# A change to a kernel

A Trainium2 kernel in raw Bass. Each change is traced through the code before it is run; then its result is given, and at the end why.

## The inputs

From the reference program:

~~~python
kernel_name = 'mk_macaron_d1_jaxref_r8_3975e0'
_drawn_inputs = setup_inputs
def setup_inputs(seed: int=0):
    np.random.seed(seed)
    _w = jnp.asarray
    def _L0_attn_setup():
        import jax, jax.numpy as jnp
        import numpy as np
        HEADS = 16
        KV_HEADS = 4
        DIM_HEAD = 128
        DIM = 256
        ROPE_BASE = 10000.0
        def rotate_half(t):
            t1, t2 = jnp.split(t, 2, axis=-1)
            return jnp.concatenate((-t2, t1), axis=-1)
        def apply_rotary(t, cos, sin):
            return t * cos + rotate_half(t) * sin
        key = jax.random.key(seed)
        ks = jax.random.split(key, 6)
        b, n = (4, 128)
        s = 1.0 / np.sqrt(DIM)
        x = jax.random.normal(ks[0], (b, n, DIM), dtype=jnp.float32)
        Wq = jax.random.normal(ks[1], (DIM, HEADS * DIM_HEAD), dtype=jnp.float32) * s
        Wk = jax.random.normal(ks[2], (DIM, KV_HEADS * DIM_HEAD), dtype=jnp.float32) * s
        Wv = jax.random.normal(ks[3], (DIM, KV_HEADS * DIM_HEAD), dtype=jnp.float32) * s
        Wo = jax.random.normal(ks[4], (HEADS * DIM_HEAD, DIM), dtype=jnp.float32) * s
        head_scale = 1.0 + 0.02 * jax.random.normal(ks[5], (1, HEADS, 1, 1), dtype=jnp.float32)
        return {'x': x, 'Wq': Wq, 'Wk': Wk, 'Wv': Wv, 'Wo': Wo, 'head_scale': head_scale}
    _L0_attn_in = _L0_attn_setup()
    def _L0_ffn_setup():
        import jax, jax.numpy as jnp
        import numpy as np
        D_MODEL = 256
        D_EXPERT = 1024
        EPS = 1e-08
        def ternary_quant(w):
            scale = jnp.mean(jnp.abs(w)) + EPS
            q = jnp.clip(jnp.round(w / scale), -1.0, 1.0) * scale
            return w + jax.lax.stop_gradient(q - w)
        key = jax.random.key(seed)
        k_x, k_up, k_gate, k_down = jax.random.split(key, 4)
        std_in = 1.0 / np.sqrt(D_MODEL)
        std_exp = 1.0 / np.sqrt(D_EXPERT)
        return {'x': jax.random.normal(k_x, (4, 256, D_MODEL), dtype=jnp.float32), 'W_up': jax.random.normal(k_up, (D_EXPERT, D_MODEL), dtype=jnp.float32) * std_in, 'W_gate': jax.random.normal(k_gate, (D_EXPERT, D_MODEL), dtype=jnp.float32) * std_in, 'W_down': jax.random.normal(k_down, (D_MODEL, D_EXPERT), dtype=jnp.float32) * std_exp}
    _L0_ffn_in = _L0_ffn_setup()
    _d = {'L0_attn_x': _L0_attn_in['x'], 'L0_attn_Wq': _L0_attn_in['Wq'], 'L0_attn_Wk': _L0_attn_in['Wk'], 'L0_attn_Wv': _L0_attn_in['Wv'], 'L0_attn_Wo': _L0_attn_in['Wo'], 'L0_attn_head_scale': _L0_attn_in['head_scale'], 'L0_ffn_W_up': _L0_ffn_in['W_up'], 'L0_ffn_W_gate': _L0_ffn_in['W_gate'], 'L0_ffn_W_down': _L0_ffn_in['W_down']}
    _x0 = _d['L0_attn_x']
    _d['L0_attn_x'] = jax.random.normal(jax.random.fold_in(jax.random.key(seed), 1), (16, 256, 256), dtype=_x0.dtype)
    del _x0
    return _d
def setup_inputs(seed=0):
    import zlib
    import numpy as np
    out = dict(_drawn_inputs(seed))
    spreads = {}
    factors = {}
    for name, (base, spread) in spreads.items():
        noise = np.random.default_rng([zlib.crc32(name.encode()), seed]).standard_normal(out[name].shape)
        drawn = base * np.exp(spread * noise) if base else spread * noise
        out[name] = jnp.asarray(drawn.astype(out[name].dtype))
    for name, factor in factors.items():
        out[name] = (out[name] * factor).astype(out[name].dtype)
    return out
~~~

## The kernel

This version passes the check below. Parts that the changes do not touch are left out, as marked.

~~~python
from contextlib import ExitStack
import numpy as np
import concourse.bass as bass
from concourse import mybir
F32 = mybir.dt.float32
F16 = mybir.dt.float16
BF16 = mybir.dt.bfloat16
ALU = mybir.AluOpType
ACT = mybir.ActivationFunctionType
AX = mybir.AxisListType
BATCH, SEQ, D = 16, 256, 256
HEADS, KV, DH = 16, 4, 128
E = 1024
TOK = BATCH * SEQ
P = 128
DC = D // P
FC = E // P
TILE = 512
TILES = TOK // TILE
SUB = TILE // P
PAIRS = HEADS // 2
STEPS = BATCH * PAIRS
# ... lines 23 to 26 left out
VS = 2.0 ** -8
PS = 2.0 ** 12
HSC = 2.0 ** -5
MASKED = -1e36
def program(nc, x, wq, wk, wv, wo, hscale, wu, wg, wd, cos_t, sin_t, out):
    ctx = ExitStack()
    with ctx:
# ... lines 34 to 37 left out
        def sem(name):
            return ctx.enter_context(nc.semaphore(name))
        X = sb("X", [P, TOK // P * D], F32)
        XH = sb("XH", [P, DC, TOK], F16)
        XL = sb("XL", [P, DC, TOK], F16)
        TU = sb("TU", [P, DC, E], F16)
        TG = sb("TG", [P, DC, E], F16)
        TD = sb("TD", [P, FC, D], F16)
        WQH, WQL = (sb(n, [P, DC, HEADS * DH], F16) for n in ("WQH", "WQL"))
        WKH, WKL = (sb(n, [P, DC, KV * DH], F16) for n in ("WKH", "WKL"))
        WVH, WVL = (sb(n, [P, DC, KV * DH], F16) for n in ("WVH", "WVL"))
        WOH, WOL = (sb(n, [P, HEADS, D], F16) for n in ("WOH", "WOL"))
        ARENA = sb("ARENA", [P, 8192], F32)
        RQ, RO = ARENA[:, 0:4096], ARENA[:, 4096:8192]
        OH = ARENA[:, 0:2048].bitcast(F16)
        OL = ARENA[:, 2048:4096].bitcast(F16)
        XN7 = ARENA[:, 4096:5120].rearrange("p (b n) -> p b n", b=4)
        IDF = sb("IDF", [P, P], F32)
        MASK = sb("MASK", [P, 2 * P], F32)
        SCR = sb("SCR", [P, 9216], F32)
        RU, RG, RD = X[:, 4096:6144], X[:, 6144:8192], SCR[:, 4096:6144]
        RK, RV = SCR[:, 7168:8192], SCR[:, 8192:9216]
        def pieces(lo, hi, dt, b):
            a = SCR[:, lo:hi]
            return (a.bitcast(dt) if dt is not F32 else a).rearrange("p (b n) -> p b n", b=b)
        SG, H32 = pieces(0, 1024, F32, 2), pieces(1024, 2048, F32, 2)
        HH, HL = pieces(2048, 3072, F16, 4), pieces(3072, 4096, F16, 4)
        XN = pieces(6144, 7168, F32, 4)
# ... lines 66 to 75 stand in the diff
        ST = sb("ST", [P, 4, 6], F32)
        MV = sb("MV", [P, 4, 2], F32)
        VE = sb("VE", [P, 4], F32)
        RSTD = sb("RSTD", [P, 4], F32)
        NEGHALF = sb("NEGHALF", [P, 4], F32)
        WARM = sb("WARM", [P, 2], F32)
        HS = sb("HS", [P, HEADS], F32)
        PSUMS = sb("PSUMS", [P, 4], F32)
        FTOT = sb("FTOT", [P, 4], F32)
# ... lines 85 to 102 left out
        NM = sb("NM", [P, 2, 4], F32)
        RS = sb("RS", [P, 2, 4], F32)
        RI = sb("RI", [P, 2, 4], F32)
        bank = [pb(f"bank{i}") for i in range(8)]
        UB, GB, YB, TB = bank[0:2], bank[2:4], bank[4:6], bank[6:8]
        PJ, SBK, OB, WB = bank[0:2], bank[2:4], bank[4], bank[5]
        xin = [sem(f"x_in{i}") for i in range(4)]
        ffn_raw = [sem(f"ffn_raw{i}") for i in range(3)]
        attn_raw, hs_in, tab_in = sem("attn_raw"), sem("hs_in"), sem("tab_in")
        consts = sem("consts_ready")
        neghalf = sem("neghalf_ready")
        f_part = [sem(f"f_partial{i}") for i in range(3)]
        tern = [sem(f"ternary_ready{i}") for i in range(3)]
        f_tot, f_sc, tern_a, less = (sem(n) for n in ("f_total", "f_scales", "tern_first_cmp", "tern_cmp"))
        a_sc_dve = sem("a_scale_steps")
        hs_mul, a_part, a_tot, a_sc = sem("wo_head_scaled"), sem("a_partial"), sem("a_total"), sem("a_scales")
        w_hi, w_ready = sem("w_hi"), sem("attn_weights_ready")
        ln_st, ln_mv, ln_ve, ln_rs, ln_xn, ln_t, ln_xh, ln_xl = (
            sem("ln_" + n) for n in ("stats", "meanvar", "vareps", "rstd", "xn", "turned", "xh", "xl"))
        ff = [{n: sem(f"{n}_{l}") for n in ("u_done", "g_done", "silu_done", "h_done", "hh_done", "hl_done",
                                            "down_done", "y_done", "x_done")} for l in range(2)]
        half_done, out_done = sem("last_sums_half_done"), sem("out_done")
        proj, swap, mul, add, qk_hi, qk_lo, v_hi, v_lo = (
# ... lines 126 to 133 stand in the diff
        ov = out.rearrange("b (t p) d -> p (b t) d", p=P)
        XV = X[:, :].rearrange("p (j d) -> p j d", d=D)
        def wait(eng, s, value):
            if not isinstance(value, int) or value > 0:
                eng.wait_ge(s, value)
        def wait_alone(eng, s, value):
            if not isinstance(value, int):
                value = eng.to_reg(value)
                eng.wait_ge(consts, 5)
# ... lines 143 to 145 left out
        CUTS = [(RQ, WQH, WQL, 1024, 0), (RK, WKH, WKL, 256, 1), (RV, WVH, WVL, 256, 2), (RO, WOH, WOL, 1024, 3)]
# ... lines 147 to 152 left out
        def quarter(i, q):
            raw, t = ((RU, TU), (RG, TG), (RD, TD))[i]
            if i < 2:
                cut = lambda a: a[:, :, q * 256:(q + 1) * 256]
                return cut(raw.rearrange("p (c e) -> p c e", c=DC)), cut(t)
            return raw[:, q * 512:(q + 1) * 512], flat(t)[:, q * 512:(q + 1) * 512]
        def real(b, i, lag):
            return not isinstance(b, int) or 0 <= PAIRS * b + i - lag < STEPS
        def ln_jobs(n):
            if isinstance(n, int) and n == 0:
                return [(-1, 3, 5, 1, 1)]
            if isinstance(n, int) and n == TILES - 1:
                return [(4, 5, 6, 2 * n, n - 1)]
            return [(0, 1, 2, 2 * n, n + 1), (4, 5, 6, 2 * n + 1, n - 1)]
        def ends(b):
            return None if isinstance(b, int) and not 0 <= b - 2 < BATCH else b - 2
        def batches(eng, body):
            body(0)
            body(1)
# ... lines 172 to 179 stand in the diff
                body(n)
        block = ctx.enter_context(nc.Block())
        @block.sync
        def _(sp):
            sp.dma_start(XV[:, 0:4, :], xv[:, 0:4, :]).then_inc(xin[0], 16)
            sp.dma_start(RU, wu.rearrange("(c p) e -> p c e", p=P)).then_inc(ffn_raw[0], 16)
            sp.dma_start(RG, wg.rearrange("(c p) e -> p c e", p=P)).then_inc(ffn_raw[1], 16)
            sp.dma_start(RD, wd.rearrange("(c p) d -> p c d", p=P)).then_inc(ffn_raw[2], 16)
            sp.dma_start(XV[:, 4:8, :], xv[:, 4:8, :]).then_inc(xin[1], 16)
            sp.dma_start(XV[:, 8:12, :], xv[:, 8:12, :]).then_inc(xin[2], 16)
            sp.dma_start(RK, wk.rearrange("(c p) e -> p c e", p=P)).then_inc(attn_raw, 16)
            sp.dma_start(RV, wv.rearrange("(c p) e -> p c e", p=P)).then_inc(attn_raw, 16)
            sp.dma_start(RQ, wq.rearrange("(c p) e -> p c e", p=P)).then_inc(attn_raw, 16)
            sp.dma_start(RO, wo.rearrange("(h p) d -> p h d", p=P)).then_inc(attn_raw, 16)
# ... lines 194 to 199 stand in the diff
            for half in range(2):
                j = TOK // P - SUB + 2 * half
                sp.wait_ge(ff[1]["x_done"], j + 2)
                sp.dma_start(ov[:, j:j + 2, :], XV[:, j:j + 2, :]).then_inc(out_done, 16)
            sp.wait_ge(out_done, 16 * (TILES + 1))
        @block.gpsimd
        def _(gp):
            gp.memset(NEGHALF[:, :], -0.5).then_inc(neghalf, 1)
            gp.memset(PMAX[:, :], 0.0).then_inc(consts, 1)
            gp.memset(IDF[:, :], 0.0).then_inc(consts, 1)
            gp.memset(MASK[:, :], 0.0).then_inc(consts, 1)
            gp.wait_ge(consts, 3)
            gp.affine_select(out=IDF[:, :], in_=IDF[:, :], compare_op=ALU.not_equal, fill=1.0, base=0,
                             pattern=[[-1, P]], channel_multiplier=1).then_inc(consts, 1)
            gp.affine_select(out=MASK[:, P:2 * P], in_=MASK[:, P:2 * P], compare_op=ALU.is_ge, fill=MASKED, base=0,
                             pattern=[[-1, P]], channel_multiplier=1).then_inc(consts, 1)
            def rstd(q):
                wait(gp, ln_xn, 4 * q)
                wait_alone(gp, ln_mv, 4 * q + 4)
                gp.tensor_scalar(VE[:, :], MV[:, :, 1], 1.0 / LNS ** 2, EPS / LNS ** 2, ALU.mult, ALU.add).then_inc(ln_ve, 1)
                gp.wait_ge(ln_ve, q + 1)
                gp.tensor_tensor(RSTD[:, :], VE[:, :], NEGHALF[:, :], ALU.pow).then_inc(ln_rs, 1)
            def compare(f):
                for i, q in LESS[f]:
                    gp.wait_ge(f_sc, (1, 4, 6)[i])
                    raw, t = quarter(i, q)
                    gp.tensor_scalar(t, raw, FNEG[:, i:i + 1], None, ALU.is_lt).then_inc(less, 1)
            def ffn(layer, n, jobs):
                s = ff[layer]
                for f in range(FC):
                    gp.wait_ge(s["hh_done"], FC * n + f + 1)
                    gp.tensor_tensor(HL[:, f % 4, :], H32[:, f % 2, :], HH[:, f % 4, :], ALU.subtract).then_inc(s["hl_done"], 1)
# ... lines 232 to 236 left out
                    if layer == 0 and isinstance(n, int) and (n, f) == (2, 6):
                        gp.wait_ge(a_part, 11)
                        gp.partition_all_reduce(AMAX[:, :], PM4[:, :], P, bass.bass_isa.ReduceOp.max).then_inc(a_tot, 1)
                    if layer == 1 and isinstance(n, int) and n == 0 and f == 0:
                        rows_rstd(BATCH - 1)
            def rope_add(r, m):
                wait(gp, qk_lo, r - 1)
                gp.wait_ge(mul, r + 1)
                gp.tensor_tensor(QK[:, m, :], M1[:, m, :], M2[:, m, :], ALU.add).then_inc(add, 1)
            def rope_lo(r, m, hi, lo):
                gp.wait_ge(qk_hi, r + 1)
                gp.tensor_tensor(lo, QK[:, m, :], hi, ALU.subtract).then_inc(qk_lo, 1)
            def rows_rstd(e):
                wait_alone(gp, a_mv, 2 * e + 2)
                gp.tensor_scalar(VE[:, 0:2], MV[:, 0:2, 1], 1.0 / LNS ** 2, EPS / LNS ** 2, ALU.mult, ALU.add).then_inc(a_ve, 1)
                gp.wait_ge(a_ve, e + 1)
                gp.tensor_tensor(RSTD[:, 0:2], VE[:, 0:2], NEGHALF[:, 0:2], ALU.pow).then_inc(a_rs, 1)
            def norm(e, par):
# ... lines 255 to 263 stand in the diff
                    u, t = 2 * b + g, PAIRS * b + i
                    r, m = 5 * u + 1 + k, (5 * g + 1 + k) % 2
                    if real(b, i, 0):
                        if k == 0:
                            if isinstance(b, int) and b + i == 0:
                                gp.wait_ge(ff[0]["down_done"], FC * TILES - 2)
                            rope_add(r - 1, 1 - m)
                        if isinstance(b, int) and b + i == 0:
                            gp.wait_ge(ff[0]["down_done"], FC * TILES)
                        rope_add(r, m)
                    if real(b, i, 2):
                        norm(t - 2, i % 2)
                    if real(b, i, 0):
# ... lines 277 to 279 left out
                    if i == 0 and ends(b) is not None:
                        rows_rstd(ends(b))
                    if isinstance(b, int) and (b, i) == (0, 0):
                        rstd(2 * TILES - 1)
            gp.wait_ge(neghalf, 1)
            rstd(0)
            for i in range(3):
                if i == 2:
                    compare(-1)
                gp.wait_ge(f_part[i], 1)
                gp.partition_all_reduce(FTOT[:, i:i + 1], PSUMS[:, i:i + 1], P, bass.bass_isa.ReduceOp.add).then_inc(f_tot, 1)
# ... lines 291 to 299 left out
        def _(act):
# ... lines 301 to 303 left out
            def ln_hi(q, tile, banks=TB):
                for c in range(DC):
                    act.wait_ge(ln_t, 2 * q + c + 1)
                    act.copy(XH[:, c, bass.ds(tile * TILE, TILE)], banks[c][:, :]).then_inc(ln_xh, 1)
            def ffn(layer, n, jobs):
                s = ff[layer]
                for f in range(FC):
                    j = FC * n + f
                    act.wait_ge(s["u_done"], j + 1)
                    wait(act, s["h_done"], j - 1)
                    act.activation(SG[:, f % 2, :], UB[f % 2][:, :], ACT.Silu, scale=SU16[:, 0:1]).then_inc(s["silu_done"], 1)
                    if layer == 0 and isinstance(n, int) and n + f == 0:
# ... lines 316 to 318 left out
                    wait(act, s["down_done"], j - 3)
                    act.copy(HH[:, f % 4, :], H32[:, f % 2, :]).then_inc(s["hh_done"], 1)
                    for _, _, ft, q, tile in jobs:
                        if f == ft:
                            ln_hi(q, tile)
                    if layer == 0:
                        weights(n, f)
# ... lines 326 to 332 stand in the diff
                    if f == 0:
                        act.wait_ge(hs_in, 16)
                        act.wait_ge(attn_raw, 64)
                    for h in range(2 * f, 2 * f + 2):
                        act.mul(RO[:, h * D:(h + 1) * D], RO[:, h * D:(h + 1) * D], HS[:, h:h + 1]).then_inc(hs_mul, 1)
                if not isinstance(n, int) and f in (1, 3, 4, 5):
                    act.wait_ge(a_sc, 1)
                    raw, hi, _, size, c = CUTS[(1, 3, 4, 5).index(f)]
# ... lines 341 to 347 stand in the diff
            act.activation(flat(TU), RU, ACT.Abs, accum_out=PSUMS[:, 0:1]).then_inc(f_part[0], 1)
            ln_hi(0, 0)
            act.wait_ge(ffn_raw[1], 16)
            act.activation(flat(TG), RG, ACT.Abs, accum_out=PSUMS[:, 1:2]).then_inc(f_part[1], 1)
            act.wait_ge(f_sc, 1)
            for n in range(CUT0):
                ffn(0, n, ln_jobs(n))
            with act.Fori(CUT0, TILES - 1) as n:
                ffn(0, n, ln_jobs(n))
            ffn(0, TILES - 1, ln_jobs(TILES - 1))
            def rope_swap(r, m, bk):
                wait(act, add, r - 1)
                for d, s in ((0, 64), (64, 0)):
                    last = act.copy(M2[d:d + 64, m, :], bk[s:s + 64, :])
                last.then_inc(swap, 1)
            def batch(b):
                for i in range(PAIRS):
                    g, k = divmod(i, 4)
                    u, t = 2 * b + g, PAIRS * b + i
                    if real(b, i, 0):
                        r, m = 5 * u + 1 + k, (5 * g + 1 + k) % 2
                        if k == 0:
                            act.wait_ge(proj, 6 * u + 1)
                            if isinstance(b, int) and b + i == 0:
                                act.wait_ge(ff[0]["hl_done"], FC * TILES - 1)
                            rope_swap(r - 1, 1 - m, PJ[0])
                        act.wait_ge(proj, 6 * u + 2 + k)
                        if isinstance(b, int) and b + i == 0:
                            act.wait_ge(ff[0]["hl_done"], FC * TILES)
                        rope_swap(r, m, PJ[(k + 1) % 2])
                        if isinstance(b, int) and b + i == 0:
# ... lines 379 to 412 stand in the diff
                            wait(act, s_done, 8 * u - 8)
                            act.copy(KH[:, g, :], QK[:, 1 - m, :]).then_inc(qk_hi, 1)
                        act.wait_ge(add, r + 1)
                        wait(act, s_done, 2 * t - 2)
                        act.copy(QH[:, i % 2, :], QK[:, m, :]).then_inc(qk_hi, 1)
                    if isinstance(b, int) and (b, i) == (0, 3):
# ... lines 419 to 422 left out
        def _(pe):
            def turn(q, rows=XN, banks=TB):
                wait(pe, ln_xl, 2 * q)
                for s in range(SUB):
                    pe.wait_ge(ln_xn, 4 * q + s + 1)
                for c in range(DC):
                    for s in range(SUB):
                        last = pe.transpose(banks[c][:, s * P:(s + 1) * P], rows[:, s, c * P:(c + 1) * P], IDF[:, :])
                    last.then_inc(ln_t, 1)
            def up(layer, n, f):
                s = ff[layer]
                j = FC * n + f
                cols = bass.ds(n * TILE, TILE)
# ... lines 436 to 438 left out
                wait(pe, s["silu_done"], j - 1)
                for a, xs in enumerate((XH, XL)):
                    if making and f == 0:
                        pe.wait_ge((ln_xh, ln_xl)[a], 2)
                    for c in range(DC):
                        last = pe.matmul(UB[f % 2][:, :], TU[:, c, f * P:(f + 1) * P], xs[:, c, cols],
                                         start=a + c == 0, stop=a + c == 2)
                last.then_inc(s["u_done"], 1)
                if making:
                    pe.wait_ge(tern[1], f // 2 + 1)
                wait(pe, s["h_done"], j - 1)
                for a, xs in enumerate((XH, XL)):
                    for c in range(DC):
                        last = pe.matmul(GB[f % 2][:, :], TG[:, c, f * P:(f + 1) * P], xs[:, c, cols],
                                         start=a + c == 0, stop=a + c == 2)
                last.then_inc(s["g_done"], 1)
            def down(layer, n, f):
# ... lines 456 to 458 left out
                if f == 0:
                    wait(pe, s["x_done"], SUB * n)
                if isinstance(n, int) and n == 0:
                    if layer == 0 and f % 2 == 0:
                        pe.wait_ge(tern[2], f // 2 + 1)
                    if layer == 1 and f == 0:
                        pe.wait_ge(x2, 2 * BATCH)
                for sub in range(SUB):
                    for a, hs in enumerate((HH, HL)):
                        last = pe.matmul(YB[sub // 2][:, (sub % 2) * D:(sub % 2 + 1) * D], hs[:, f % 4, sub * P:(sub + 1) * P],
                                         TD[:, f, :], start=f == 0 and a == 0 and sub % 2 == 0,
                                         stop=f == FC - 1 and a == 1, skip_group_check=True)
                    if layer == 1 and isinstance(n, int) and (n, f, sub) == (TILES - 1, FC - 1, 1):
                        last.then_inc(half_done, 1)
                last.then_inc(s["down_done"], 1)
            def pairs(dst, lh, ll, rh, rl, n, start, stop):
                todo = [(l, r, c) for l, r in ((lh, rh), (lh, rl), (ll, rh)) for c in range(n)]
                for x, (l, r, c) in enumerate(todo):
                    last = pe.matmul(dst, l(c), r(c), start=start and x == 0, stop=stop and x == len(todo) - 1,
                                     skip_group_check=True)
                return last
            def project_qk(dst, wh, wl, h0, b):
                cols = bass.ds(b * SEQ, SEQ)
                for hh in range(2):
                    w = slice((h0 + hh) * DH, (h0 + hh + 1) * DH)
                    last = pairs(dst[:, hh * SEQ:(hh + 1) * SEQ], lambda c: wh[:, c, w], lambda c: wl[:, c, w],
                                 lambda c: XH[:, c, cols], lambda c: XL[:, c, cols], DC, hh == 0, hh == 1)
                last.then_inc(proj, 1)
# ... lines 487 to 502 left out
            pe.wait_ge(consts, 5)
# ... lines 504 to 508 left out
            with pe.Fori(CUT0, TILES - 1) as n:
# ... lines 510 to 513 left out
            def project_v(dst, b, g):
                for j in range(2):
                    rows = bass.ds(b * SEQ + j * P, P)
                    w = slice(g * 256, g * 256 + 256)
                    last = pairs(dst[:, j * 256:(j + 1) * 256], lambda c: XH[:, c, rows], lambda c: XL[:, c, rows],
                                 lambda c: WVH[:, c, w], lambda c: WVL[:, c, w], DC, j == 0, j == 1)
                last.then_inc(proj, 1)
            def scores(t, i, u):
                pe.wait_ge(qk_lo, 5 * u + i % 4 + 2)
                g, kv = i // 4, i % 4 // 2
                for hh in range(2):
                    wait(pe, ex, 2 * t + hh - 1)
                    bk = SBK[hh]
                    for blk, (lo, hi) in enumerate(BLOCKS):
                        q = [a[:, i % 2, hh * SEQ + blk * P:hh * SEQ + (blk + 1) * P] for a in (QH, QL)]
                        k = [a[:, g, kv * SEQ:kv * SEQ + hi - lo] for a in (KH, KL)]
# ... lines 530 to 566 stand in the diff
                    wait(pe, x2, 2 * (b - 1))
                for h in (2 * i, 2 * i + 1):
                    for j in range(2):
                        rows = slice(h * SEQ + j * P, h * SEQ + (j + 1) * P)
                        last = pairs(WB[:, j * 256:(j + 1) * 256], lambda c: OH[:, rows], lambda c: OL[:, rows],
                                     lambda c: WOH[:, h, :], lambda c: WOL[:, h, :], 1, h == 0 and j == 0, h == HEADS - 1 and j == 1)
                if i == PAIRS - 1:
                    last.then_inc(w_done, 1)
            def batch(b):
                for i in range(PAIRS):
                    g, k = divmod(i, 4)
                    u, t = 2 * b + g, PAIRS * b + i
                    unit = lambda lag: 2 * b + (i - lag) // 4
                    if real(b, i, 0):
                        if k == 0:
                            wait(pe, mul, 5 * u)
                            if not isinstance(b, int) or b + i > 0:
                                project_qk(PJ[0], WKH, WKL, 2 * g, b)
                            wait(pe, v_lo, u)
                        else:
                            pe.wait_ge(mul, 5 * u + k)
                        if isinstance(b, int) and b + i == 0:
                            pe.wait_ge(ff[0]["silu_done"], FC * TILES)
                        project_qk(PJ[(k + 1) % 2], WQH, WQL, 8 * g + 2 * k, b)
                        if isinstance(b, int) and b + i == 0:
                            for f in range(FC - LAG, FC):
# ... lines 593 to 612 stand in the diff
                        output(b, i)
            batches(pe, batch)
            ffn(1, 0, [], False)
            with pe.Fori(1, TILES) as n:
                ffn(1, n, [], True)
            for f in range(FC - LAG, FC):
                down(1, TILES - 1, f)
        @block.vector
        def _(ve):
            def stats(q, tile):
                for s in range(SUB):
                    ve.bn_stats(ST[:, s, :], X[:, bass.ds(tile * (SUB * D) + s * D, D)]).then_inc(ln_st, 1)
# ... lines 625 to 627 left out
            def center(q, tile, rows=XN):
                ve.wait_ge(ln_rs, q + 1)
                wait(ve, ln_t, 2 * q)
                for s in range(SUB):
                    ve.tensor_scalar(rows[:, s, :], X[:, bass.ds(tile * (SUB * D) + s * D, D)], MV[:, s, 0:1],
                                     RSTD[:, s:s + 1], ALU.subtract, ALU.mult).then_inc(ln_xn, 1)
            def ln_lo(q, tile, banks=TB):
                for c in range(DC):
                    cols = bass.ds(tile * TILE, TILE)
                    ve.wait_ge(ln_xh, 2 * q + c + 1)
                    ve.tensor_tensor(XL[:, c, cols], banks[c][:, :], XH[:, c, cols], ALU.subtract).then_inc(ln_xl, 1)
            def residual(layer, tile):
                s = ff[layer]
                last = layer == 1 and isinstance(tile, int) and tile == TILES - 1
# ... lines 642 to 645 left out
                for sub in range(SUB):
                    if last and sub == 2:
                        ve.wait_ge(s["down_done"], FC * TILES)
                    rows = X[:, bass.ds(tile * (SUB * D) + sub * D, D)]
                    ve.scalar_tensor_tensor(rows, YB[sub // 2][:, (sub % 2) * D:(sub % 2 + 1) * D], CY[:, 0:1], rows,
                                            ALU.mult, ALU.add).then_inc(s["x_done"], 1)
            def ffn(layer, n, jobs, prev):
                s = ff[layer]
                for f in range(FC):
# ... lines 655 to 657 left out
                    wait(ve, s["hl_done"], j - 1)
                    ve.scalar_tensor_tensor(H32[:, f % 2, :], SG[:, f % 2, :], CS[:, 0:1], GB[f % 2][:, :],
                                            ALU.mult, ALU.mult).then_inc(s["h_done"], 1)
# ... lines 661 to 678 left out
            def weights(n, f):
# ... lines 680 to 694 left out
                elif f in (2, 4, 5, 6):
                    i = (2, 4, 5, 6).index(f)
                    raw, hi, lo, size, c = CUTS[i]
                    cols = bass.ds((n - CUT0) * size, size)
# ... lines 699 to 701 left out
            def ternary(f):
                for i, q in TERNARY[f]:
# ... lines 704 to 711 left out
                    ve.scalar_tensor_tensor(t, raw, FHALF[:, i:i + 1], t, ALU.is_gt, ALU.subtract).then_inc(tern[i], 1)
# ... lines 713 to 716 left out
            def ternary_scale(i):
# ... lines 718 to 721 left out
                for dst, by in outs:
                    last = ve.tensor_scalar(dst[:, i:i + 1], FTOT[:, i:i + 1], by / (D * E), by * 1e-8, ALU.mult, ALU.add)
                last.then_inc(f_sc, 1)
                ve.wait_ge(f_sc, (1, 4, 6)[i])
                if i == 0:
                    ve.reciprocal(FREC[:, 0:1], FSC[:, 0:1]).then_inc(f_sc, 1)
                    ve.wait_ge(f_sc, 2)
                    ve.tensor_scalar(CS[:, :], FREC[:, 0:1], HSC, None, ALU.mult).then_inc(f_sc, 1)
                if i == 1:
                    ve.tensor_tensor(CY0[:, :], FSC[:, 0:1], FSC[:, 1:2], ALU.mult).then_inc(f_sc, 1)
                    ve.wait_ge(f_sc, 5)
                if i == 2:
                    ve.tensor_tensor(CY[:, :], CY0[:, :], FSC[:, 2:3], ALU.mult).then_inc(f_sc, 1)
                    ve.wait_ge(f_sc, 7)
            def scales():
# ... lines 737 to 741 left out
                ve.tensor_tensor(CW0[:, :], AMG[:, 2:3], AMG[:, 3:4], ALU.mult).then_inc(a_sc_dve, 1)
# ... lines 743 to 745 left out
                ve.tensor_scalar(AFAC[:, :], AREC[:, :], WTOP, None, ALU.mult).then_inc(a_sc, 1)
            ve.wait_ge(xin[0], 16)
            stats(0, 0)
            ve.wait_ge(consts, 5)
# ... lines 750 to 762 left out
            def rope_mul(r, m, bk):
                wait(ve, add, r - 1)
                ve.wait_ge(swap, r + 1)
                two = lambda a: a.rearrange("p (h n) -> p h n", h=2)
                for dst, src, tb in ((M1[:, m, :], bk[:, :], COS), (M2[:, m, :], M2[:, m, :], SIN)):
                    last = ve.tensor_tensor(two(dst), two(src), tb[:, :].unsqueeze(1).to_broadcast([P, 2, SEQ]), ALU.mult)
                last.then_inc(mul, 1)
            def batch(b):
                for i in range(PAIRS):
                    g, k = divmod(i, 4)
                    u, t = 2 * b + g, PAIRS * b + i
                    r, m = 5 * u + 1 + k, (5 * g + 1 + k) % 2
                    if i == 0 and ends(b) is not None:
                        rows_residual(ends(b))
                    if k == 0 and real(b, i, 0):
                        rope_mul(r - 1, 1 - m, PJ[0])
                    if real(b, i, 2):
                        e, par = t - 2, i % 2
                        for hh in range(2):
                            wait_alone(ve, s_done, 2 * e + hh + 1)
                            for blk, (lo, hi) in enumerate(BLOCKS):
                                c = 2 * hh + blk
                                last = ve.tensor_tensor_reduce(SBK[hh][:, lo:hi], SBK[hh][:, lo:hi], MASK[:, 256 - (hi - lo):256],
                                                               SCQ[:, 0:1], 3e38, ALU.add, ALU.min, NM[:, par, c:c + 1])
                            last.then_inc(mx, 1)
                    if real(b, i, 0):
                        rope_mul(r, m, PJ[(k + 1) % 2])
                    if isinstance(b, int) and (b, i) == (0, 0):
                        residual(0, TILES - 1)
                        ve.wait_ge(ff[0]["x_done"], SUB * TILES)
# ... lines 793 to 820 stand in the diff
                        ln_lo(2 * TILES - 1, TILES - 1, YB)
                    if isinstance(b, int) and (b, i) == (0, 2):
                        center(2 * TILES - 1, TILES - 1, XN7)
            def rows_residual(e):
                ve.wait_ge(w_done, e + 1)
                for j in range(2):
                    rows = X[:, bass.ds(e * (2 * D) + j * D, D)]
                    ve.scalar_tensor_tensor(rows, WB[:, j * 256:(j + 1) * 256], CW[:, 0:1], rows, ALU.mult, ALU.add).then_inc(x2, 1)
            def rows_stats(e):
                for j in range(2):
                    wait_alone(ve, x2, 2 * e + j + 1)
                    ve.bn_stats(ST[:, j, :], X[:, bass.ds(e * (2 * D) + j * D, D)]).then_inc(a_st, 1)
                for j in range(2):
                    wait_alone(ve, a_st, 2 * e + j + 1)
                    ve.bn_aggr(MV[:, j, :], ST[:, j, :]).then_inc(a_mv, 1)
            def rows_center(e):
                ve.wait_ge(a_rs, e + 1)
                for j in range(2):
                    ve.tensor_scalar(XN2[:, j, :], X[:, bass.ds(e * (2 * D) + j * D, D)], MV[:, j, 0:1], RSTD[:, j:j + 1],
                                     ALU.subtract, ALU.mult).then_inc(a_xn, 1)
# ... lines 841 to 847 stand in the diff
                if f in (4, 6):
                    for c in range(DC):
                        rows_lo(BATCH - 1, (f - 4) // 2, c)
            batches(ve, batch)
            rows_residual(BATCH - 1)
            rows_stats(BATCH - 1)
            ffn(1, 0, [], False)
            with ve.Fori(1, TILES) as n:
                ffn(1, n, [], True)
            residual(1, TILES - 1)
def rotary_tables():
    inv = (1.0 / np.float32(10000.0) ** (np.arange(0, DH, 2, dtype=np.float32) / np.float32(DH))).astype(np.float32)
    ang = (np.arange(SEQ, dtype=np.float32)[None, :] * inv[:, None]).astype(np.float32)
# ... lines 861 to 863 left out
def kernel(**inputs):
# ... lines 865 to 868 left out
    get = lambda n: np.asarray(inputs[n])
# ... lines 870 to 882 left out
~~~

## The check

Each version is built for the chip and then run in the instruction-level simulator with its race detector on. The run must end, and the outputs must be finite and agree with the reference within bounds. A version can fail by a data race, a semaphore race, a deadlock, NaN or inf, wrong values, a read of memory that it has not written, or a refusal by the build. The simulator fills memory that was never written with NaN and refuses most reads of bytes that still belong to an earlier tile.

## Change 1, to the kernel above

~~~diff
--- before.py
+++ after.py
@@ -66,10 +66,10 @@
         M1, M2, QK = pieces(0, 1024, F32, 2), pieces(1024, 2048, F32, 2), pieces(2048, 3072, F32, 2)
         QH, QL = pieces(3072, 3584, F16, 2), pieces(3584, 4096, F16, 2)
         KH, KL = pieces(4096, 4608, F16, 2), pieces(4608, 5120, F16, 2)
-        VH, VL = pieces(5120, 5376, F16, 2), pieces(5376, 5632, F16, 2)
-        EX = SCR[:, 5632:7168].rearrange("p (b h n) -> p b h n", b=2, h=2)
-        PH = SCR[:, 7168:7936].bitcast(F16).rearrange("p (b h n) -> p b h n", b=2, h=2)
-        PL = SCR[:, 7936:8704].bitcast(F16).rearrange("p (b h n) -> p b h n", b=2, h=2)
+        VH, VL = (ARENA[:, lo:lo + 512].bitcast(F16).rearrange("p (g n) -> p g n", g=2) for lo in (6656, 7168))
+        EX = SCR[:, 5632:7168].rearrange("p (b n) -> p b n", b=2)
+        PR = ARENA[:, 5120:6656].bitcast(F16).rearrange("p (b n) -> p b n", b=2)
+        PT = SCR[:, 7168:8704].bitcast(F16).rearrange("p (b k n) -> p b k n", b=2, k=12)
         XN2 = pieces(8704, 9216, F32, 2)
         COS = sb("COS", [P, 256], F32)
         SIN = sb("SIN", [P, 256], F32)
@@ -126,8 +126,8 @@
             sem(n) for n in ("proj_done", "rope_swapped", "rope_mul", "rope_add", "qk_hi", "qk_lo", "v_hi", "v_lo"))
         s_done, mx, ex, rcp, pn = (
             sem(n) for n in ("scores_done", "max_done", "exp_done", "recip_done", "probs_normed"))
-        pt_t, p_hi, p_lo, o_done, oh, ol = (
-            sem(n) for n in ("probs_turned", "probs_hi", "probs_lo", "o_done", "o_hi", "o_lo"))
+        pt_t, row_t, p_hi, p_lo, o_done, oh, ol = (
+            sem(n) for n in ("probs_turned", "rows_turned", "probs_hi", "probs_lo", "o_done", "o_hi", "o_lo"))
         w_done, x2, a_st, a_mv, a_ve, a_rs, a_xn, a_xh, a_xl = (
             sem("at_" + n) for n in ("wo_done", "x2", "stats", "meanvar", "vareps", "rstd", "xn", "xh", "xl"))
         xv = x.rearrange("b (t p) d -> p (b t) d", p=P)
@@ -172,8 +172,6 @@
             with eng.Fori(2, BATCH) as b:
                 body(b)
             body(BATCH)
-        def turned_rows(j):
-            return 2 * STEPS + 2 * j
         def for_tiles(eng, body):
             body(0)
             with eng.Fori(1, TILES) as n:
@@ -194,6 +192,15 @@
             sp.wait_ge(tern[0], 4)
             sp.wait_ge(tern[1], 4)
             sp.dma_start(XV[:, 12:32, :], xv[:, 12:32, :]).then_inc(xin[3], 16)
+            def turn_probs(e, par):
+                sp.wait_ge(p_lo, e + 1)
+                wait(sp, o_done, e - 1)
+                sp.dma_start_transpose(PT[:, par, :, :], PR[:, par, :]).then_inc(pt_t, 16)
+            for e in range(2):
+                turn_probs(e, e)
+            with sp.Fori(1, STEPS // 2) as m:
+                for par in range(2):
+                    turn_probs(2 * m + par, par)
             with sp.Fori(0, TILES - 1) as n:
                 sp.wait_ge(ff[1]["x_done"], n * SUB + SUB)
                 sp.dma_start(ov[:, bass.ds(n * SUB, SUB), :], XV[:, bass.ds(n * SUB, SUB), :]).then_inc(out_done, 16)
@@ -255,9 +262,9 @@
                 wait_alone(gp, rcp, e + 1)
                 for hh in range(2):
                     for blk, (lo, hi) in enumerate(BLOCKS):
-                        c = 2 * hh + blk
-                        last = gp.tensor_scalar(EX[:, par, hh, lo:hi], EX[:, par, hh, lo:hi], RI[:, par, c:c + 1], PS, ALU.mult, ALU.mult)
-                    last.then_inc(pn, 1)
+                        c, lo, hi = 2 * hh + blk, 384 * hh + lo, 384 * hh + hi
+                        last = gp.tensor_scalar(EX[:, par, lo:hi], EX[:, par, lo:hi], RI[:, par, c:c + 1], PS, ALU.mult, ALU.mult)
+                last.then_inc(pn, 1)
             def batch(b):
                 for i in range(PAIRS):
                     g, k = divmod(i, 4)
@@ -326,7 +333,7 @@
                     if layer == 1 and isinstance(n, int) and n == 0 and f in (3, 5):
                         j = (f - 3) // 2
                         for c in range(DC):
-                            act.wait_ge(pt_t, turned_rows(1 + j) + c + 1)
+                            act.wait_ge(row_t, 4 * (BATCH - 1) + 2 * j + c + 1)
                             rows_hi(BATCH - 1, j, c)
             def weights(n, f):
                 if isinstance(n, int) and n == 1:
@@ -341,7 +348,7 @@
                     cols = bass.ds((n - CUT0) * size, size)
                     act.mul(flat(hi)[:, cols], raw[:, cols], AFAC[:, c:c + 1]).then_inc(w_hi, 1)
             def rows_hi(e, j, c):
-                act.copy(XH[:, c, bass.ds(e * SEQ + j * P, P)], TB[c][:, 384:512]).then_inc(a_xh, 1)
+                act.copy(XH[:, c, bass.ds(e * SEQ + j * P, P)], TB[c][:, 0:P]).then_inc(a_xh, 1)
             act.wait_ge(neghalf, 1)
             act.activation(WARM[:, 0:1], NEGHALF[:, 0:1], ACT.Silu)
             act.wait_ge(ffn_raw[0], 16)
@@ -379,34 +386,32 @@
                             act.activation(WARM[:, 1:2], NEGHALF[:, 0:1], ACT.Exp)
                     if real(b, i, 2):
                         e, par = t - 2, i % 2
-                        wait(act, pt_t, 2 * e - 2)
+                        wait(act, p_lo, e - 1)
                         for hh in range(2):
                             act.wait_ge(mx, 2 * e + hh + 1)
                             for blk, (lo, hi) in enumerate(BLOCKS):
                                 c = 2 * hh + blk
-                                last = act.activation(EX[:, par, hh, lo:hi], SBK[hh][:, lo:hi], ACT.Exp, bias=NM[:, par, c:c + 1],
+                                last = act.activation(EX[:, par, 384 * hh + lo:384 * hh + hi], SBK[hh][:, lo:hi], ACT.Exp, bias=NM[:, par, c:c + 1],
                                                       scale=-1.0, accum_out=RS[:, par, c:c + 1])
                             last.then_inc(ex, 1)
-                    if real(b, i, 4):
-                        e = t - 4
+                    if real(b, i, 5):
+                        e = t - 5
                         act.wait_ge(o_done, e + 1)
-                        h = 2 * ((i - 4) % PAIRS) * SEQ
+                        h = 2 * ((i - 5) % PAIRS) * SEQ
                         act.mul(OH[:, h:h + 2 * SEQ], OB[:, :], 1.0 / PS).then_inc(oh, 1)
                     if k == 3 and real(b, i, 0):
                         act.wait_ge(proj, 6 * u + 6)
-                        wait(act, o_done, 4 * u)
-                        act.mul(VH[:, :, :].rearrange("p j n -> p (j n)"), PJ[1][:, :], VS).then_inc(v_hi, 1)
-                    rows = i in (2, 3) and ends(b) is not None
-                    for hh in range(2):
-                        if real(b, i, 3):
-                            e = t - 3
-                            act.wait_ge(pt_t, 2 * e + hh + 1)
-                            wait(act, o_done, e - 1)
-                            act.copy(PH[:, (i - 3) % 2, hh, :], TB[hh][:, 0:384]).then_inc(p_hi, 1)
-                        elif rows:
-                            act.wait_ge(pt_t, turned_rows(0) + hh + 1)
-                        if rows:
-                            rows_hi(ends(b), i - 2, hh)
+                        wait(act, o_done, 4 * u - 4)
+                        act.mul(VH[:, g, :], PJ[1][:, :], VS).then_inc(v_hi, 1)
+                    if real(b, i, 3):
+                        e, par = t - 3, (i - 3) % 2
+                        act.wait_ge(pn, e + 1)
+                        wait(act, pt_t, 16 * (e - 1))
+                        act.copy(PR[:, par, 0:768], EX[:, par, :]).then_inc(p_hi, 1)
+                    if i in (2, 3) and ends(b) is not None:
+                        for c in range(DC):
+                            act.wait_ge(row_t, 4 * ends(b) + 2 * (i - 2) + c + 1)
+                            rows_hi(ends(b), i - 2, c)
                     if real(b, i, 0):
                         if k == 0:
                             act.wait_ge(add, r)
@@ -530,37 +535,24 @@
                         last = pairs(bk[:, lo:hi], lambda c: q[0], lambda c: q[1], lambda c: k[0], lambda c: k[1], 1, blk == 0, blk == 1)
                     last.then_inc(s_done, 1)
             def values(t, i, u):
-                kv = i % 4 // 2
+                g, kv = i // 4, i % 4 // 2
                 pe.wait_ge(v_lo, u + 1)
                 wait(pe, ol, t)
-                vs = slice(kv * DH, (kv + 1) * DH)
+                pe.wait_ge(pt_t, 16 * t + 16)
+                v = [[a[:, g, (2 * j + kv) * DH:(2 * j + kv + 1) * DH] for j in range(2)] for a in (VH, VL)]
                 for hh in range(2):
-                    pe.wait_ge(p_lo, 2 * t + hh + 1)
-                    ph, pl = PH[:, i % 2, hh, :], PL[:, i % 2, hh, :]
+                    ph, pl = (PT[:, i % 2, b0 + 3 * hh:b0 + 3 * hh + 3, :].rearrange("p k n -> p (k n)") for b0 in (0, 6))
                     o = hh * SEQ
-                    pairs(OB[:, o:o + 256], lambda c: VH[:, 0, vs], lambda c: VL[:, 0, vs],
+                    pairs(OB[:, o:o + 256], lambda c: v[0][0], lambda c: v[1][0],
                           lambda c: ph[:, 0:256], lambda c: pl[:, 0:256], 1, hh == 0, False)
-                    last = pairs(OB[:, o + 128:o + 256], lambda c: VH[:, 1, vs], lambda c: VL[:, 1, vs],
+                    last = pairs(OB[:, o + 128:o + 256], lambda c: v[0][1], lambda c: v[1][1],
                                  lambda c: ph[:, 256:384], lambda c: pl[:, 256:384], 1, False, hh == 1)
                 last.then_inc(o_done, 1)
-            def turn_probs(t, i, e, j):
-                for hh in range(2):
-                    wait(pe, p_lo, 2 * t + hh - 1)
-                    if e is not None and j in (1, 2):
-                        pe.wait_ge(a_xl, 4 * e + 2 * j + hh - 1)
-                    pe.wait_ge(pn, 2 * t + hh + 1)
-                    for blk in range(3):
-                        last = pe.transpose(TB[hh][:, blk * P:(blk + 1) * P], EX[:, i % 2, hh, blk * P:(blk + 1) * P], IDF[:, :])
-                    if e is not None and j in (0, 1):
-                        pe.wait_ge(a_xn, 2 * e + j + 1)
-                        last = pe.transpose(TB[hh][:, 384:512], XN2[:, j, hh * P:(hh + 1) * P], IDF[:, :])
-                    last.then_inc(pt_t, 1)
             def turn_rows(e, j):
-                pe.wait_ge(p_lo, 2 * STEPS)
-                pe.wait_ge(a_xl, 4 * e + 2 * j)
+                wait(pe, a_xl, 4 * e + 2 * j)
                 pe.wait_ge(a_xn, 2 * e + j + 1)
                 for c in range(DC):
-                    pe.transpose(TB[c][:, 384:512], XN2[:, j, c * P:(c + 1) * P], IDF[:, :]).then_inc(pt_t, 1)
+                    pe.transpose(TB[c][:, 0:P], XN2[:, j, c * P:(c + 1) * P], IDF[:, :]).then_inc(row_t, 1)
             def output(b, i):
                 pe.wait_ge(ol, PAIRS * (b - 1) + i + 1)
                 if i == 0:
@@ -593,20 +585,18 @@
                                 down(0, TILES - 1, f)
                     if real(b, i, 2):
                         scores(t - 2, (i - 2) % PAIRS, unit(2))
-                    if isinstance(b, int) and b == BATCH and i in (2, 3):
-                        output(b, 2 * i - 2)
-                        output(b, 2 * i - 1)
-                    if real(b, i, 4):
-                        if isinstance(b, int) and (b, i) == (0, 4):
+                    if isinstance(b, int) and b == BATCH:
+                        for pair in {2: (2, 3), 3: (4,), 4: (5,)}.get(i, ()):
+                            output(b, pair)
+                    if real(b, i, 5):
+                        if isinstance(b, int) and (b, i) == (0, 5):
                             pe.wait_ge(ln_xl, 4 * TILES)
-                        values(t - 4, (i - 4) % PAIRS, unit(4))
+                        values(t - 5, (i - 5) % PAIRS, unit(5))
                     if real(b, i, 0) and k == 3:
                         pe.wait_ge(mul, 5 * u + 4)
                         project_v(PJ[1], b, g)
-                    if real(b, i, 3):
-                        turn_probs(t - 3, (i - 3) % PAIRS, ends(b), i - 2)
-                    elif i == 3 and ends(b) is not None:
-                        turn_rows(ends(b), 1)
+                    if i in (2, 3) and ends(b) is not None:
+                        turn_rows(ends(b), i - 2)
                     if isinstance(b, int) and (b, i) == (0, 3):
                         turn(2 * TILES - 1, XN7, YB)
                     if not isinstance(b, int) or 0 < b < BATCH or b == BATCH and i in (0, 1, 6, 7):
@@ -793,28 +783,25 @@
                         stats(2 * TILES - 1, TILES - 1)
                     if real(b, i, 2):
                         ve.wait_ge(ex, 2 * e + 2)
-                        wait(ve, pn, 2 * e - 2)
+                        wait(ve, pn, e - 1)
                         ve.reciprocal(RI[:, par, :], RS[:, par, :]).then_inc(rcp, 1)
-                    if real(b, i, 4):
-                        ve.wait_ge(oh, t - 3)
-                        h = 2 * ((i - 4) % PAIRS) * SEQ
+                    if real(b, i, 5):
+                        ve.wait_ge(oh, t - 4)
+                        h = 2 * ((i - 5) % PAIRS) * SEQ
                         ve.scalar_tensor_tensor(OL[:, h:h + 2 * SEQ], OB[:, :], 1.0 / PS, OH[:, h:h + 2 * SEQ],
                                                 ALU.mult, ALU.subtract).then_inc(ol, 1)
                     if k == 3 and real(b, i, 0):
                         ve.wait_ge(v_hi, u + 1)
-                        ve.scalar_tensor_tensor(VL[:, :, :].rearrange("p j n -> p (j n)"), PJ[1][:, :], VS,
-                                                VH[:, :, :].rearrange("p j n -> p (j n)"), ALU.mult, ALU.subtract).then_inc(v_lo, 1)
+                        ve.scalar_tensor_tensor(VL[:, g, :], PJ[1][:, :], VS, VH[:, g, :], ALU.mult, ALU.subtract).then_inc(v_lo, 1)
                     if i == 1 and ends(b) is not None:
                         rows_center(ends(b))
-                    for hh in range(2):
-                        if i in (2, 3) and ends(b) is not None:
-                            ve.wait_ge(a_xh, 4 * ends(b) + 2 * (i - 2) + hh + 1)
-                        if real(b, i, 3):
-                            ve.wait_ge(p_hi, 2 * (t - 3) + hh + 1)
-                            par = (i - 3) % 2
-                            ve.tensor_tensor(PL[:, par, hh, :], TB[hh][:, 0:384], PH[:, par, hh, :], ALU.subtract).then_inc(p_lo, 1)
-                        if i in (2, 3) and ends(b) is not None:
-                            rows_lo(ends(b), i - 2, hh)
+                    if real(b, i, 3):
+                        ve.wait_ge(p_hi, t - 2)
+                        par = (i - 3) % 2
+                        ve.tensor_tensor(PR[:, par, 768:1536], EX[:, par, :], PR[:, par, 0:768], ALU.subtract).then_inc(p_lo, 1)
+                    if i in (2, 3) and ends(b) is not None:
+                        for c in range(DC):
+                            rows_lo(ends(b), i - 2, c)
                     if i == 0 and ends(b) is not None:
                         rows_stats(ends(b))
                     if isinstance(b, int) and (b, i) == (0, 3):
@@ -841,7 +828,7 @@
             def rows_lo(e, j, c):
                 cols = bass.ds(e * SEQ + j * P, P)
                 ve.wait_ge(a_xh, 4 * e + 2 * j + c + 1)
-                ve.tensor_tensor(XL[:, c, cols], TB[c][:, 384:512], XH[:, c, cols], ALU.subtract).then_inc(a_xl, 1)
+                ve.tensor_tensor(XL[:, c, cols], TB[c][:, 0:P], XH[:, c, cols], ALU.subtract).then_inc(a_xl, 1)
             def last_rows(f):
                 if f == 1:
                     rows_center(BATCH - 1)
~~~

### Trace

1. Hunks in order.
 - Layout: `VH, VL` move to `ARENA` 6656:7168 and 7168:7680. `EX` is flattened. `PR` is new at `ARENA` 5120:6656, and `PT` is new at `SCR` 7168:8704.
 - Semaphores: `row_t` is added, and `turned_rows` is removed.
 - SP: a `turn_probs` DMA transpose increments `pt_t` by 16, 128 times.
 - gpsimd: `norm` increments `pn` once per pair.
 - ACT: `rows_hi` reads `TB[c][:, 0:P]`, the `EX` write waits on `p_lo`, the O lag goes 4→5, V is stored by `g`, and the high part goes to `PR`.
 - PE: `values` reads `PT`, `turn_probs` is gone, `turn_rows` stands alone, and the tail outputs are re-spaced.
 - DVE: the low part goes to `PR`, and the lags and `rows_lo` are adapted.

2. Shapes. `PR` has 1536 F32 words, so 3072 F16 and 1536 per parity: 768 high, 768 low. `PT` has 3072 F16 = 2·12·128. `VH` has 512 words, so 1024 F16 and 512 per `g`, which matches a `PJ[1]` of 512 columns. Column `j*256 + kv*128` equals `(2*j+kv)*DH`. `EX` gives 768 per parity, and head `hh` starts at 384·hh. Everything fits inside existing tensors.

3. Transposed layout. The high blocks are 0..5 and the low blocks 6..11. `values` takes `b0 + 3*hh` for b0 in (0, 6), three blocks each. The first two meet key block 0 and the third key block 1, as the old `TB` columns 0:256 and 256:384 did. The source is 2-byte SBUF with 128 partitions, issued from SP, with an SBUF destination. Those points satisfy the Trainium skill's DMA transpose constraints (page "DMA: Bandwidth & Descriptors"). The exact block order of the call is not shown; `[p, k, n]` is the natural one.

4. Does `PR` or `VH` overwrite live raw Wo in `RO`? Both are written by ACT from slot (0,3). `v_hi` waits on `proj` 6, and PE reached that behind `mul`, which DVE raised after its weight cuts. ACT's own cuts come before DVE's, which wait for `w_hi`. `XN7` ends at 5120, where `PR` begins. `PT` over `RK, RV` is written only after `p_lo`, also behind the DVE cuts. No overlap in time.

5. `EX` reuse. ACT writes pair e after `wait(act, p_lo, e - 1)`, which covers the low cut of e-2. The high copy of e-2 came before that low cut, which waited for `p_hi`. The norm of e-2 preceded `act.wait_ge(pn, e + 1)` for that pair. `RI` waits `pn` ≥ e-1, meaning norm e-2 is finished; `pn` is now one per pair, so the count fits.

6. `PR` reuse. High e waits `pt_t` ≥ 16(e-1), meant as transposes 0..e-2 finished. Low e waits `p_hi` ≥ t-2 = e+1. `PT` reuse: DMA e waits `o_done` ≥ e-1, so values 0..e-2 are finished. The intended thresholds are arithmetically right.

7. `VH[:, g]` for unit u waits `o_done` ≥ 4u-4. The last reader of unit u-2 is pair 4(u-2)+3 = 4u-5, giving count 4u-4. That exactly releases the slot. `VL` follows through `v_hi`.

8. Deadlock? In slot t PE's values(t-5) needs DMA t-5, whose `p_lo` comes from DVE in slot t-2. Its `o_done` need is t-6, met in slot t-2 by values(t-7). ACT's high copy of e in slot e+3 needs DMA e-2, issued after slot e+1. For b=16 the outputs are 0, 1, then (2,3), 4, 5, 6, 7. Pair 5 is t=125, whose `ol` comes in slot 130 (i=2), and it is output at i=4. SP runs 2 + 63·2 = 128 transposes before the output loop. No cycle appears.

9. Rows. `turn_rows(e, j)` waits `a_xl` ≥ 4e+2j, the number of earlier `rows_lo`. ACT waits `row_t` 4e+2j+c+1. For e=15 ACT uses 60+2j+c+1, the same formula. DVE waits `a_xh` before reading the same bank, so ACT and DVE stay apart in each bank. The PE calls for e=15 are in left-out lines.

10. First `OB` use moves to (0,5), still guarded by `ln_xl` 4·TILES. `OH` pair p is read by `output` in slot 8b+p and rewritten in slot 8b+p+5 behind `o_done`. Safe.

11. Now `pt_t` itself. Every transpose increments this one semaphore by 16, and there are intermediate waits: PE `pe.wait_ge(pt_t, 16 * t + 16)` and ACT `wait(act, pt_t, 16 * (e - 1))`. Can DMA e+1 be issued while DMA e is in flight? SP needs `p_lo` ≥ e+2 and `o_done` ≥ e.

12. For `p_lo` e+2, DVE needs ACT's high copy of e+1, which waits `pt_t` ≥ 16e: only DMAs 0..e-1. `o_done` ≥ e means values 0..e-1, which need DMAs 0..e-1. The scores, `pn` and `rcp` of e+1 never depend on `pt_t` of e. DVE in slot e+4 also waits `oh` for e-1, again only `o_done` e. So nothing makes SP see DMA e finished before issuing DMA e+1.

13. With e=0: DMA 0 is issued at `p_lo` 1. ACT's high copy for pair 1 has `16 * (1 - 1)` = 0, so no wait. DMA 1 is issued at `p_lo` 2 with `o_done` threshold 0, so no wait. Both can be in flight while PE waits `pt_t` ≥ 16 for pair 0. Middle, e=60: DMA 61 needs `pt_t` 960, while PE waits 976 for DMA 60. The same gap is there up to DMAs 126 and 127.

14. Does the common SP queue close it? The same DMA page says the increments come from up to 16 engines finishing independently, completion is not FIFO per issuing engine, and two DMAs in flight on one semaphore can meet a threshold before the earlier has landed. It asks for one semaphore per in-flight slot. PE's wait for 16 can thus be met by increments of DMA 0 and DMA 1 together. The older loads with intermediate use have `xin[i]` and `ffn_raw[i]` apart, and `out_done` is awaited only at its total.

15. Ranking: the ambiguous `pt_t` wait exists from the first pair, whatever the timing, and is the only fault found. Resulting stale `PT` data would be its consequence. The block order of the transpose and leniency toward one queue remain uncertain. The forecast is a semaphore race on `pt_t`.

Verdict before the run: it fails with a semaphore race (chance of passing: 33 in 100).

### Result

The version failed with a semaphore race.

~~~text
SemaphoreRace: SP (I-68) increments semaphore 170:probs_turned from 16 to 32 and is not ordered after PE (I-3219)'s wait for it >= 16, which can be met by SP (I-66) (incremented it to 16) and also by this update: on hardware the wait may pass after either.
~~~

## Trying a fix

Steps 11 to 14 found this: I-66 raises probs_turned to 16 for pair 0, I-68 raises it to 32 for pair 1, and PE's I-3219 waits for 16 with nothing ordering I-68 after it. Each parity needs its own semaphore and counts.

~~~diff
--- before.py
+++ after.py
@@ -127,6 +127,7 @@
         s_done, mx, ex, rcp, pn = (
             sem(n) for n in ("scores_done", "max_done", "exp_done", "recip_done", "probs_normed"))
-        pt_t, row_t, p_hi, p_lo, o_done, oh, ol = (
-            sem(n) for n in ("probs_turned", "rows_turned", "probs_hi", "probs_lo", "o_done", "o_hi", "o_lo"))
+        pt_t = [sem(f"probs_turned{i}") for i in range(2)]
+        row_t, p_hi, p_lo, o_done, oh, ol = (
+            sem(n) for n in ("rows_turned", "probs_hi", "probs_lo", "o_done", "o_hi", "o_lo"))
         w_done, x2, a_st, a_mv, a_ve, a_rs, a_xn, a_xh, a_xl = (
             sem("at_" + n) for n in ("wo_done", "x2", "stats", "meanvar", "vareps", "rstd", "xn", "xh", "xl"))
@@ -196,5 +197,5 @@
                 sp.wait_ge(p_lo, e + 1)
                 wait(sp, o_done, e - 1)
-                sp.dma_start_transpose(PT[:, par, :, :], PR[:, par, :]).then_inc(pt_t, 16)
+                sp.dma_start_transpose(PT[:, par, :, :], PR[:, par, :]).then_inc(pt_t[par], 16)
             for e in range(2):
                 turn_probs(e, e)
@@ -407,5 +408,5 @@
                         e, par = t - 3, (i - 3) % 2
                         act.wait_ge(pn, e + 1)
-                        wait(act, pt_t, 16 * (e - 1))
+                        wait(act, pt_t[par], 8 * (e - par))
                         act.copy(PR[:, par, 0:768], EX[:, par, :]).then_inc(p_hi, 1)
                     if i in (2, 3) and ends(b) is not None:
@@ -539,5 +540,5 @@
                 pe.wait_ge(v_lo, u + 1)
                 wait(pe, ol, t)
-                pe.wait_ge(pt_t, 16 * t + 16)
+                pe.wait_ge(pt_t[i % 2], 8 * (t - i % 2) + 16)
                 v = [[a[:, g, (2 * j + kv) * DH:(2 * j + kv + 1) * DH] for j in range(2)] for a in (VH, VL)]
                 for hh in range(2):
~~~

Transpose e+2, the next on its semaphore, waits for o_done e+1, which values(e) raises after its own wait. ACT's wait precedes transpose e through p_hi and p_lo. For e=2 and e=3 ACT waits for 16, and PE for 32, as one and two transposes require. The new risks are one more semaphore and the parity counts. The block order in PT, never yet proven by a run, is the larger doubt. A pass is likelier than not. Chance of passing: 77 in 100.

The patched version passed the check.

The run confirms the cause and that `PT`'s block order matches `values`. The patched version was not run on a chip. Splitting `pt_t` by parity cures the fault: PE's wait for a pair now counts transposes of its own parity alone, and the next of these waits behind `o_done`. The cost is one more semaphore; no wait is added, so transposes e and e+1 may still be in flight together. The halves of the patch were not tested apart.

## Why change 1 failed

An increment that a wait did not count, and that could help meet it in place of one that it did count, must be ordered after the wait or after the increments that it did count. The message applies that rule. The Trainium skill's page "DMA: Bandwidth & Descriptors" gives its ground on trn2, where stale data was observed. A chip could therefore let PE read `PT`, or ACT overwrite `PR`, too early (not run). Before the change PE raised `pt_t` itself, one step after each head's matrix transposes, so its increments came in program order.

The trace in hindsight. The forecast was right. Steps 11 to 14 decided it and hold: step 12 shows that transpose e+1 needs only transposes 0 to e-1, and step 13 gives the pair that fits the message. Step 3 left the block order of the transpose as a guess, and steps 4 and 9 lean partly on left-out lines. The patched version keeps the `PR` and `PT` layouts, the block indices and the lag of 5, so the simulator accepts them. The result settles the doubt about one queue: issuing all transposes from SP does not order their increments against PE's wait.

To carry over. When a change puts repeated DMAs on one semaphore that is awaited at intermediate values, check for each wait that every DMA it does not count is issued after that wait, or after the DMAs that it counts have completed. Where neither holds, add that order or put the uncounted DMA on another semaphore, as the patch does by parity.
